# A change to a kernel

A Trainium2 kernel in Tile for eight cores. Each change is traced through the code before it is run; then its result is given, and at the end why.

## The reference

~~~python
import numpy as np
import jax
import jax.numpy as jnp
def _softmax(x, axis=-1):
    return jax.nn.softmax(x, axis=axis)
def _gelu(x):
    return jax.nn.gelu(x, approximate=True)
def _silu(x):
    return jax.nn.silu(x)
def _sigmoid(x):
    return jax.nn.sigmoid(x)
def _layernorm(x, axis=-1, eps=1e-05):
    m = jnp.mean(x, axis=axis, keepdims=True)
    v = jnp.var(x, axis=axis, keepdims=True)
    return (x - m) / jnp.sqrt(v + eps)
def _scatter_add(tgt, idx, src, axis=0):
    return tgt.at[idx].add(src)
def _segment_sum(src, seg, n):
    return jax.ops.segment_sum(src, seg, n)
kernel_name = 'mk_metaformer_d1_conv_nhwc512_r4_25d84a'
def setup_float32(seed: int=0):
    np.random.seed(seed)
    _w = jnp.asarray
    def _rec_inputs():
        import jax
        import jax.numpy as jnp
        _gk = jax.random.key(0)
        x = -0.0001538 + 1 * jax.random.normal(jax.random.fold_in(_gk, 1), (16, 16, 48, 128), jnp.float32)
        return x
    x = _rec_inputs()
    def _L0_conv_setup():
        import jax, jax.numpy as jnp
        import numpy as np
        import math
        H = 8
        MAX_POS = 48
        MAX_PART = 16
        def _rel_bias(table, L, max_len):
            b = table[max_len - L:max_len + L - 1]
            idx = jnp.arange(L)
            rel = idx[None, :] - idx[:, None] + (L - 1)
            return jnp.transpose(b[rel], (2, 0, 1))
        key = jax.random.key(0)
        ks = jax.random.split(key, 7)
        B, N, T, C = (16, 16, 48, 128)
        s = 0.02
        return {'x': jax.random.normal(ks[0], (B, N, T, C), jnp.float32), 'Wq': jax.random.normal(ks[1], (C, C), jnp.float32) * s, 'Wk': jax.random.normal(ks[2], (C, C), jnp.float32) * s, 'Wv': jax.random.normal(ks[3], (C, C), jnp.float32) * s, 'Wo': jax.random.normal(ks[4], (C, C), jnp.float32) * s, 'rel_pos_bias': jax.random.normal(ks[5], (2 * MAX_POS - 1, H), jnp.float32) * s, 'particle_rel_pos_bias': jax.random.normal(ks[6], (2 * MAX_PART - 1, H), jnp.float32) * s}
    _L0_conv_all = _L0_conv_setup()
    _L0_conv_in = {k: v for k, v in _L0_conv_all.items() if k in ('Wq', 'Wk', 'Wv', 'Wo', 'rel_pos_bias', 'particle_rel_pos_bias')}
    del _L0_conv_all
    def _L0_ffn_setup():
        import jax, jax.numpy as jnp
        import numpy as np
        K = 2
        key = jax.random.key(0)
        ks = jax.random.split(key, 6)
        B, T, d, E, dff = (2, 512, 128, 8, 512)
        x = jax.random.normal(ks[0], (B, T, d), dtype=jnp.float32)
        Wg = jax.random.normal(ks[1], (d, E), dtype=jnp.float32) * 0.02
        W1 = jax.random.normal(ks[2], (E, d, dff), dtype=jnp.float32) * 0.02
        b1 = jnp.zeros((E, dff), dtype=jnp.float32)
        W2 = jax.random.normal(ks[3], (E, dff, d), dtype=jnp.float32) * 0.02
        b2 = jnp.zeros((E, d), dtype=jnp.float32)
        return {'x': x, 'Wg': Wg, 'W1': W1, 'b1': b1, 'W2': W2, 'b2': b2}
    _L0_ffn_all = _L0_ffn_setup()
    _L0_ffn_in = {k: v for k, v in _L0_ffn_all.items() if k in ('Wg', 'W1', 'b1', 'W2', 'b2')}
    del _L0_ffn_all
    return {'x': x, 'L0_conv_Wq': _L0_conv_in['Wq'], 'L0_conv_Wk': _L0_conv_in['Wk'], 'L0_conv_Wv': _L0_conv_in['Wv'], 'L0_conv_Wo': _L0_conv_in['Wo'], 'L0_conv_rel_pos_bias': _L0_conv_in['rel_pos_bias'], 'L0_conv_particle_rel_pos_bias': _L0_conv_in['particle_rel_pos_bias'], 'L0_ffn_Wg': _L0_ffn_in['Wg'], 'L0_ffn_W1': _L0_ffn_in['W1'], 'L0_ffn_b1': _L0_ffn_in['b1'], 'L0_ffn_W2': _L0_ffn_in['W2'], 'L0_ffn_b2': _L0_ffn_in['b2']}
def reference_float32(x, L0_conv_Wq, L0_conv_Wk, L0_conv_Wv, L0_conv_Wo, L0_conv_rel_pos_bias, L0_conv_particle_rel_pos_bias, L0_ffn_Wg, L0_ffn_W1, L0_ffn_b1, L0_ffn_W2, L0_ffn_b2):
    import jax
    import jax.numpy as jnp
    def _L0_conv_ref(x, Wq, Wk, Wv, Wo, rel_pos_bias, particle_rel_pos_bias):
        import jax, jax.numpy as jnp
        import numpy as np
        import math
        H = 8
        MAX_POS = 48
        MAX_PART = 16
        def _rel_bias(table, L, max_len):
            b = table[max_len - L:max_len + L - 1]
            idx = jnp.arange(L)
            rel = idx[None, :] - idx[:, None] + (L - 1)
            return jnp.transpose(b[rel], (2, 0, 1))
        B, N, T, C = x.shape
        hd = C // H
        L = N * T
        xf = x.reshape(B, L, C)
        q = (xf @ Wq).reshape(B, L, H, hd).transpose(0, 2, 1, 3)
        k = (xf @ Wk).reshape(B, L, H, hd).transpose(0, 2, 1, 3)
        v = (xf @ Wv).reshape(B, L, H, hd).transpose(0, 2, 1, 3)
        att = jnp.einsum('bhqd,bhkd->bhqk', q, k) * (1.0 / math.sqrt(hd))
        att = att.reshape(B, H, N, T, N, T)
        bias_t = _rel_bias(rel_pos_bias, T, MAX_POS).reshape(1, H, 1, T, 1, T)
        bias_p = _rel_bias(particle_rel_pos_bias, N, MAX_PART).reshape(1, H, N, 1, N, 1)
        att = att + bias_t + bias_p
        causal = jnp.tril(jnp.ones((T, T), dtype=bool))
        att = jnp.where(causal[None, None, None, :, None, :], att, -jnp.inf)
        att = jax.nn.softmax(att.reshape(B, H, L, L), axis=-1)
        y = att @ v
        y = y.transpose(0, 2, 1, 3).reshape(B, L, C) @ Wo
        return y.reshape(B, N, T, C)
    def _L0_ffn_ref(x, Wg, W1, b1, W2, b2):
        import jax, jax.numpy as jnp
        import numpy as np
        K = 2
        logits = jnp.einsum('btd,de->bte', x, Wg)
        probs = jax.nn.softmax(logits, axis=-1)
        top_p, _top_i = jax.lax.top_k(probs, K)
        top_p = top_p / jnp.sum(top_p, axis=-1, keepdims=True)
        b2_sum = jnp.sum(b2, axis=0)
        out = jnp.zeros_like(x)
        for i in range(K):
            w_in = x * top_p[..., i:i + 1]
            h = jax.nn.gelu(jnp.einsum('btd,edf->ebtf', w_in, W1) + b1[:, None, None, :], approximate=False)
            out = out + jnp.einsum('ebtf,efd->btd', h, W2) + b2_sum
        return out
    def _gn(v, G=32, eps=1e-05):
        B_, H_, W_, C_ = v.shape
        g = v.reshape(B_, H_, W_, G, C_ // G)
        m = jnp.mean(g, axis=(1, 2, 4), keepdims=True)
        s = jnp.var(g, axis=(1, 2, 4), keepdims=True)
        return ((g - m) / jnp.sqrt(s + eps)).reshape(v.shape)
    def _ln_c(v, eps=1e-06):
        m = jnp.mean(v, axis=-1, keepdims=True)
        s = jnp.var(v, axis=-1, keepdims=True)
        return (v - m) / jnp.sqrt(s + eps)
    def _ln_t(v, eps=1e-05):
        m = jnp.mean(v, axis=-1, keepdims=True)
        s = jnp.var(v, axis=-1, keepdims=True)
        return (v - m) / jnp.sqrt(s + eps)
    def _to_tokens(v):
        B_, H_, W_, C_ = v.shape
        return v.reshape(B_, H_ * W_, C_)
    def _from_tokens(t, like):
        return t.reshape(like.shape)
    x = x + _L0_conv_ref(_ln_c(x), L0_conv_Wq, L0_conv_Wk, L0_conv_Wv, L0_conv_Wo, L0_conv_rel_pos_bias, L0_conv_particle_rel_pos_bias)
    t = _to_tokens(x)
    t = t + _L0_ffn_ref(_ln_t(t), L0_ffn_Wg, L0_ffn_W1, L0_ffn_b1, L0_ffn_W2, L0_ffn_b2)
    x = _from_tokens(t, x)
    return x
_drawn_inputs = setup_float32
def setup_float32(seed=0):
    import zlib
    import numpy as np
    out = dict(_drawn_inputs(seed))
    spreads = {'L0_ffn_b1': (0.0, 0.1), 'L0_ffn_b2': (0.0, 0.1)}
    factors = {'L0_conv_Wq': 8.0,
     'L0_conv_Wk': 8.0,
     'L0_conv_Wv': 8.0,
     'L0_conv_Wo': 8.0,
     'L0_conv_rel_pos_bias': 8.0,
     'L0_conv_particle_rel_pos_bias': 8.0,
     'L0_ffn_Wg': 8.0}
    for name, (base, spread) in spreads.items():
        noise = np.random.default_rng([zlib.crc32(name.encode()), seed]).standard_normal(out[name].shape)
        drawn = base * np.exp(spread * noise) if base else spread * noise
        out[name] = jnp.asarray(drawn.astype(out[name].dtype))
    for name, factor in factors.items():
        out[name] = (out[name] * factor).astype(out[name].dtype)
    return out
def setup_inputs():
    return {k: jnp.asarray(v).astype(jnp.bfloat16) for k, v in setup_float32(0).items()}
def reference(**inputs):
    out = reference_float32(**{k: v.astype(jnp.float32) for k, v in inputs.items()})
    return jax.tree.map(lambda v: v.astype(jnp.bfloat16), out)
~~~

## The kernel

This version passes the check below. Parts that the changes do not touch are left out, as marked.

~~~python
import math
import concourse.bass as bass
import concourse.tile as tile
from concourse import mybir
from concourse.masks import make_identity
BF = mybir.dt.bfloat16
F32 = mybir.dt.float32
ALU = mybir.AluOpType
ACTF = mybir.ActivationFunctionType
NB = 2
T, N, C = 48, 16, 128
L = T * N
TL, TG = 6, 8
NI = 12
MASK = -1.0e30
def input_shard_spec():
    return {"x": (("core_a", "core_b", "hbm"), None, None, None)}
def kernel(tc: tile.TileContext, ins: dict, outs: list) -> None:
    nc = tc.nc
    x, out = ins["x"], outs[0]
    Wq, Wk, Wv, Wo = (ins["L0_conv_" + n] for n in ("Wq", "Wk", "Wv", "Wo"))
    rel, prel = ins["L0_conv_rel_pos_bias"], ins["L0_conv_particle_rel_pos_bias"]
    Wg, W1, b1, W2, b2 = (ins["L0_ffn_" + n] for n in ("Wg", "W1", "b1", "W2", "b2"))
    from contextlib import ExitStack
    with ExitStack() as ctx:
# ... lines 26 to 32 left out
        def six_at(off):
            def view(shape, dtype=F32, name="six"):
                return ps_six.tile(shape, dtype, name=name, offset=4 * off)[:]
            return view
        m_count = [0]
        m_tags = [["m0", "m1"]]
        def m_tile(shape, dtype, name):
            m_count[0] += 1
            return ps_m.tile(shape, dtype, name=name, tag=m_tags[0][m_count[0] % len(m_tags[0])])
        halves = [True]
        def mm(out, lhsT, rhs, start=True, stop=True):
            for c0 in ((0, 64) if halves[0] else (0,)):
                c = slice(c0, c0 + 64) if halves[0] else slice(0, 128)
                nc.tensor.matmul(out[c], lhsT=lhsT[:, c], rhs=rhs, start=start, stop=stop, skip_group_check=True)
        def tp(out, in_, ident=None):
            ident = identity if ident is None else ident
            for c0 in ((0, 64) if halves[0] else (0,)):
                c = slice(c0, c0 + 64) if halves[0] else slice(0, 128)
                nc.tensor.transpose(out[c], in_[:, c], ident[:])
        ET = mybir.EngineType
        ctx.enter_context(tc.manual_schedule(engines={ET.PE, ET.Activation, ET.DVE, ET.Pool}))
        X = const.tile([128, NB, L], BF, name="X")
        def load_x(eng, b, c0=0, c1=TL * C):
            eng.dma_start(out=X[:, b, c0:c1], in_=x[b].rearrange("n (tg tl) c -> (n tg) (tl c)", tl=TL)[:, c0:c1])
        wq = const.tile([128, 128], BF, name="wq")
        wk = const.tile([128, 128], BF, name="wk")
        wv = const.tile([128, 128], BF, name="wv")
        Tt = const.tile([128, T, 8], BF, name="Tt")
        Pt = const.tile([128, N, 8], BF, name="Pt")
        ra, pa = rel[:, :], prel[:, :]
        def load_tables(eng, h0):
            eng.dma_start(out=Tt[h0 + 16:h0 + 64].rearrange("p t h -> p (t h)"),
                          in_=bass.AP(ra.tensor, ra.offset, [[8, 48], [1, 384]]))
            eng.dma_start(out=Pt[h0:h0 + 16].rearrange("p t h -> p (t h)"),
                          in_=bass.AP(pa.tensor, pa.offset, [[8, 16], [1, 128]]))
        load_x(nc.sync, 0, 0, 384)
        load_x(nc.sync, 0, 384, 768)
        eps1 = const.tile([128, 1], F32, name="eps1")
        Et = const.tile([128, T], BF, name="Et")
        En = const.tile([128, N], BF, name="En")
        maskc = const.tile([128, 4], F32, name="maskc")
# ... lines 74 to 76 left out
        warm = const.tile([128, 512], BF, name="warm")
# ... lines 78 to 86 left out
        woa = const.tile([128, 2, 128], BF, name="woa")
        wg = const.tile([128, 8], BF, name="wg")
        b2r = const.tile([128, 128], BF, name="b2r")
        w1 = const.tile([128, 8, 512], BF, name="w1")
        w1raw = const.tile([128, 8, 512], BF, name="w1raw")
        w1last = const.tile([128, 8, 512], BF, name="w1last")
        w2 = const.tile([128, 32, 128], BF, name="w2")
# ... lines 94 to 107 left out
        mhalf = const.tile([128, 6], F32, name="mhalf")
        ebase = const.tile([128, 6], F32, name="ebase")
        sel4 = const.tile([128, 4], BF, name="sel4")
        onec = const.tile([128, 1], BF, name="onec")
# ... lines 112 to 116 left out
        ident = identity = const.tile([128, 128], BF, name="ident")
        perm = const.tile([128, 128], BF, name="perm")
        def half_consts(h0):
            hs = slice(h0, h0 + 64)
            nc.gpsimd.affine_select(out=Et[hs], in_=Et[hs], pattern=[[1, T]],
                                    compare_op=ALU.is_equal, fill=0.0, base=-63, channel_multiplier=1)
            nc.gpsimd.affine_select(out=En[hs], in_=En[hs], pattern=[[1, N]],
                                    compare_op=ALU.is_equal, fill=0.0, base=-15, channel_multiplier=1)
        def head_mask(h0):
            m = maskc[h0:h0 + 64]
            nc.gpsimd.affine_select(out=m, in_=m, pattern=[[-16, 4]],
                                    compare_op=ALU.is_ge, fill=0.0, base=0, channel_multiplier=1)
            nc.gpsimd.affine_select(out=m, in_=m, pattern=[[16, 4]],
                                    compare_op=ALU.is_ge, fill=0.0, base=15, channel_multiplier=-1)
        def causal(h0):
            hs = slice(h0, h0 + 64)
            nc.gpsimd.affine_select(out=Tt[hs], in_=Tt[hs], pattern=[[-1, T], [0, 8]],
                                    compare_op=ALU.is_ge, fill=MASK, base=63, channel_multiplier=-1)
        QAt = [const.tile([128, 2, L], BF, name=f"qa{b}") for b in range(NB)]
        QA = [[QAt[b][:, g] for g in range(2)] for b in range(NB)]
        KBt = [const.tile([128, 2, 4, NI, 64], BF, name=f"kb{b}") for b in range(NB)]
        KB = [[KBt[b][:, g] for g in range(2)] for b in range(NB)]
        VB = [const.tile([128, NI, 4, 64], BF, name=f"vb{b}") for b in range(NB)]
        qrows = [slice(0, 64), slice(64, 128)]
        brows = [slice(64, 128), slice(0, 64)]
        def onehot_rows(copy, g, parts=(0, 1)):
            r = brows[g]
            o = QA[0][g][r].rearrange("p (t n) -> p t n", n=N)
            if 0 in parts:
                copy(out=o, in_=Et[r].unsqueeze(2).broadcast_to([64, T, N]))
            if 1 in parts:
                copy(out=o[0:16], in_=En[r][0:16].unsqueeze(1).broadcast_to([16, T, N]))
        def bias_rows(eng, g, i0, ni):
            r = brows[g]
            eng.tensor_tensor(
                out=KB[0][g][r, :, i0:i0 + ni, :].rearrange("p a i (tl n) -> p a (i tl) n", n=N),
                in0=Tt[r, 4 * i0:4 * (i0 + ni), 4 * g:4 * g + 4].rearrange("p t a -> p a t").unsqueeze(3).broadcast_to([64, 4, 4 * ni, N]),
                in1=Pt[r, :, 4 * g:4 * g + 4].rearrange("p n a -> p a n").unsqueeze(2).broadcast_to([64, 4, 4 * ni, N]),
                op=ALU.add)
        def vb_static(b, eng):
            for e_, i0 in zip(eng, (0, 6)):
                e_.memset(VB[b][:, i0:i0 + 6], 0.0)
        def vb_ones(b, eng):
            for a2 in range(2):
                eng.memset(VB[b][64 * a2:64 * a2 + 64, :, :, 32 * a2 + 16:32 * a2 + 17], 1.0)
        def ln_stats(src, tg, nt=TL):
            st = work.tile([128, nt, 6], F32, name="st", tag="st" + tg)
            mv = work.tile([128, nt, 2], F32, name="mv", tag="mv" + tg)
            for tl in range(nt):
                nc.vector.bn_stats(out=st[:, tl, :], in_=src[:, tl, :])
            for tl in range(nt):
                nc.vector.bn_aggr(out=mv[:, tl, :], in_=st[:, tl, :])
            return mv
        def ln_rstd(mv, eps, tg, nt=TL):
            rs = work.tile([128, nt], F32, name="rs", tag="rs" + tg)
            ve = work.tile([128, nt], F32, name="ve", tag="ve" + tg)
            nc.vector.tensor_scalar(out=ve[:], in0=mv[:, :, 1], scalar1=eps, scalar2=None, op0=ALU.add)
            nc.gpsimd.tensor_tensor(out=rs[:], in0=ve[:], in1=mhalf[:, 0:nt], op=ALU.pow)
            return rs
        def ln_apply(src, dst, mv, rs, tls=range(TL)):
            for tl in tls:
                nc.vector.tensor_scalar(out=dst[:, tl, :], in0=src[:, tl, :], scalar1=mv[:, tl, 0:1],
                                        scalar2=rs[:, tl:tl + 1], op0=ALU.subtract, op1=ALU.mult)
        def x_tok(b):
            return X[:, b, :].rearrange("p (tl c) -> p tl c", c=C)
        XT = [const.tile([128, L], BF, name=f"XT{b}") for b in range(NB)]
        kT = [const.tile([128, L], BF, name=f"kT{b}") for b in range(NB)]
        def make_xt(b, xn, after=None):
            pt = m_tile([128, TL, 128], BF, "pt")
            for tl in range(TL):
                tp(pt[:, tl, :], xn[:, tl, :], perm)
            if after is not None:
                after()
            xt_out(b, pt)
        def xt_out(b, pt):
            for h in range(2):
                nc.vector.tensor_copy(
                    XT[b][:].rearrange("c (tg tl n) -> c tl tg n", tl=TL, n=N)[:, :, 4 * h:4 * h + 4],
                    pt[:].rearrange("c tl (tg n) -> c tl tg n", n=N)[:, :, 4 * h:4 * h + 4])
        def proj(b, w, h, out=None):
            p = m_tile([128, 384], F32, "pj") if out is None else out
            mm(p, w, XT[b][:, 384 * h:384 * h + 384])
            return p
        def k_out(b, p, h, c0=0, c1=384):
            nc.vector.tensor_copy(kT[b][:, 384 * h + c0:384 * h + c1], p[:, c0:c1])
        def q_out(b, p, c0, n, g, eng):
            r = qrows[g]
            o, i = QA[b][g][r, c0:c0 + n], p[r, 0:n]
            if eng is nc.scalar:
                nc.scalar.mul(out=o, in_=i, mul=0.25)
            else:
                nc.vector.tensor_scalar(out=o, in0=i, scalar1=0.25, scalar2=None, op0=ALU.mult)
        def k_blocks(b, g, i0, ni, src=None, eng=nc.vector):
            r = qrows[g]
            for ua in range(4):
                src = kT[b] if src is None else src
                eng.tensor_scalar(out=KB[b][g][r, ua, i0:i0 + ni, :],
                                  in0=src[r, 64 * i0:64 * (i0 + ni)].rearrange("p (i k) -> p i k", k=64),
                                  scalar1=maskc[r, ua:ua + 1], scalar2=None, op0=ALU.mult)
        def v_proj(b, i0):
            pv = m_tile([128, 6, 4, 16], F32, "pv")
            for i in range(6):
                for a2 in range(2):
                    nc.tensor.matmul(pv[64 * a2:64 * a2 + 64, i], lhsT=XT[b][:, 64 * (i0 + i):64 * (i0 + i) + 64],
                                     rhs=wv[:].rearrange("c (p a e) -> c a p e", a=2, e=16)[:, a2],
                                     start=(i == 0), stop=(i == 5), skip_group_check=True)
            for a2 in range(2):
                r = slice(64 * a2, 64 * a2 + 64)
                nc.vector.tensor_copy(VB[b][r, i0:i0 + 6, :, 32 * a2:32 * a2 + 16], pv[r])
        last_exp = [None]
        NOSYNC = mybir.DependencyInfo(mybir.DependencyClass.NoSync, mybir.DependencyReason.DATA)
        pieces = []
        pos = 0
        for i in range(NI):
            for u in range(2):
                q = 64 * i
                while q < L:
                    n = min(512 - pos % 512, (512 if q < 512 else L) - q)
                    pieces.append((pos, n, i, u, q))
                    pos += n
                    q += n
# ... lines 238 to 240 left out
        for t0 in range(0, total, 1024):
# ... lines 242 to 244 left out
            while any(lists):
                av += [l.pop(0) for l in lists if l]
            ptiles.append((t0, min(1024, total - t0), mine, av))
        for tile_ in ptiles:
            for pc in tile_[3]:
                key = (pc[3], pc[4] >= 512)
                first_k.setdefault(key, pc)
                last_k[key] = pc
        lo_end = max(j for j, t_ in enumerate(ptiles) for pc in t_[3] if pc[4] < 512)
        s_count = [0]
        def s_step(b, g, tile_):
            t0, w, mine, _ = tile_
            S = six_at(1024 * (s_count[0] % 2))([128, 1024])
            s_count[0] += 1
            P = ppool.tile([128, 1024], BF, name="P")
            for (p, n, i, u, q) in mine:
                for a2 in range(2):
                    rows = slice(64 * a2, 64 * a2 + 64)
                    nc.tensor.matmul(S[rows, p - t0:p - t0 + n], lhsT=KB[b][g][:, 2 * u + a2, i, :],
                                     rhs=QA[b][g][:, q:q + n], start=True, stop=True)
            last_exp[0] = nc.scalar.activation(out=P[:, :w], in_=S[:, :w], func=ACTF.Exp)
            return P
        def av_step(b, g, tile_, P, accs):
            t0, w, _, av = tile_
            for pc in av:
                p, n, i, u, q = pc
                hi = q >= 512
                q0 = q - 512 * hi
                nc.tensor.matmul(accs[hi][64 * u:64 * u + 64, q0:q0 + n], lhsT=VB[b][:, i, 2 * g + u, :],
                                     rhs=P[:, p - t0:p - t0 + n], start=first_k[(u, hi)] is pc,
                                     stop=last_k[(u, hi)] is pc, skip_group_check=True)
        YSt = [const.tile([128, 2, L], BF, name=f"ys{b}") for b in range(NB)]
        YS = [[YSt[b][:, g] for g in range(2)] for b in range(NB)]
        def attention_stream(order, stages):
            slots = [(b, g, j) for (b, g) in order for j in range(len(ptiles))]
            accs = {}
            pend = []
            def flush():
                b, g, j, P = pend.pop(0)
                if j == 0:
                    accs[(b, g)] = [six_at(2048)([128, 512]), six_at(2560)([128, 256])]
                a = accs[(b, g)]
                av_step(b, g, ptiles[j], P, a)
                if j == lo_end:
                    nc.vector.tensor_copy(YS[b][g][:, 0:512], a[0])
                if j == len(ptiles) - 1:
                    nc.vector.tensor_copy(YS[b][g][:, 512:768], a[1])
            for k, (b, g, j) in enumerate(slots):
                P = s_step(b, g, ptiles[j])
                pend.append((b, g, j, P))
                while len(pend) > (2 if k > 5 else 3) and not (pend[0][2] == 0 and len(pend) == 3 and k > 5):
                    flush()
                for f in stages.get(k, ()):
                    f()
            while pend:
                flush()
        flag = const.tile([1, NB], mybir.dt.int32, name="flag")
        okc = const.tile([128, NB], F32, name="okc")
        okb = const.tile([128, NB], BF, name="okb")
        SAFE = float(48 * 128)
        def check(b, lt):
            lf = lt[:].rearrange("p g j a -> p (g j a)")
            ge = work.tile([128, 48], F32, name="ge")
            nc.vector.tensor_scalar(out=ge[:], in0=lf, scalar1=1e-25, scalar2=None, op0=ALU.is_ge)
            ok = work.tile([128, 48], F32, name="ok")
            nc.vector.scalar_tensor_tensor(out=ok[:], in0=lf, scalar=1e30, in1=ge[:],
                                           op0=ALU.is_le, op1=ALU.mult, accum_out=okc[:, b:b + 1])
            nc.vector.tensor_copy(okb[:, b:b + 1], okc[:, b:b + 1])
        def count_bad(b):
            pc = m_tile([64, 1], F32, "pc")
            nc.tensor.matmul(pc[:], lhsT=okb[:, b:b + 1].broadcast_to([128, 64]), rhs=onec[:], start=True, stop=True)
            nc.vector.tensor_scalar(out=flag[:, b:b + 1], in0=pc[0:1], scalar1=-1.0, scalar2=SAFE, op0=ALU.mult, op1=ALU.add)
        selh = const.tile([4, 4, 64], BF, name="selh")
        def make_selh():
            nc.gpsimd.memset(selh[:], 1.0)
            nc.gpsimd.affine_select(out=selh[:], in_=selh[:], pattern=[[-1, 4], [0, 64]], compare_op=ALU.is_equal,
                                    fill=0.0, base=0, channel_multiplier=1)
        def attention_with_max(b, s_tile, acc_tile):
            kg = w1raw[:, 0:6, :].rearrange("p e f -> p (e f)").rearrange("p (a i k) -> p a i k", a=4, i=NI)
            vg = w1last[:, 0:3, :].rearrange("p e f -> p (e f)").rearrange("p (i g k) -> p i g k", i=NI, g=1)
            qg = w1last[:, 3:5, :].rearrange("p e f -> p (e f)")[:, 0:L].unsqueeze(1)
            with tc.For_i(0, 2, 1) as g:
                nc.vector.tensor_copy(qg, QAt[b][:, bass.ds(g, 1), :])
                nc.vector.tensor_copy(kg.rearrange("p a i k -> p (a i k)").unsqueeze(1),
                                      KBt[b][:].rearrange("p g a i k -> p g (a i k)")[:, bass.ds(g, 1), :])
                nc.vector.tensor_copy(vg, VB[b][:].rearrange("p i (g u) k -> p i g (u k)", u=2)[:, :, bass.ds(g, 1), :])
                mx = const.tile([128, 6, 4], F32, name="mx", tag="mx")
                nc.vector.memset(mx[:], -3.0e38)
                with tc.For_i(0, NI, 1) as i:
                    for j in range(6):
                        sp = s_tile([128, 4, 64], F32, "sp")
                        nc.tensor.matmul(sp[:], lhsT=qg[:, 0, 128 * j:128 * j + 128],
                                         rhs=kg[:, :, bass.ds(i, 1), :].rearrange("p a i k -> p a (i k)"),
                                         start=True, stop=True)
                        m1 = work.tile([128, 4], F32, name="m1")
                        nc.vector.tensor_reduce(out=m1[:], in_=sp[:], axis=mybir.AxisListType.X, op=ALU.max)
                        nc.vector.tensor_tensor(out=mx[:, j, :], in0=mx[:, j, :], in1=m1[:], op=ALU.max)
                nm = work.tile([128, 6, 4], BF, name="nm")
                nc.vector.tensor_scalar(out=nm[:], in0=mx[:], scalar1=-1.0, scalar2=None, op0=ALU.mult)
                pn = s_tile([4, L], BF, "pn")
                for j in range(6):
                    nc.tensor.transpose(pn[:, 128 * j:128 * j + 128], nm[:, j, :], ident[:])
                nmt = const.tile([4, L], BF, name="nmt", tag="nmt")
                nc.vector.tensor_copy(nmt[:], pn[:])
                ya = const.tile([128, L], F32, name="ya", tag="ya")
                nc.vector.memset(ya[:], 0.0)
                with tc.For_i(0, NI, 1) as i:
                    kbi = work.tile([128, 4, 64], BF, name="kbi")
                    nc.vector.tensor_copy(kbi[:], kg[:, :, bass.ds(i, 1), :].rearrange("p a i k -> p a (i k)"))
                    vbi = work.tile([128, 128], BF, name="vbi")
                    nc.vector.tensor_copy(vbi[:], vg[:, bass.ds(i, 1), 0, :].rearrange("p i k -> p (i k)"))
                    for q0 in (0, 384):
                        acc = acc_tile([128, 512], F32, "gacc")
                        for u in range(2):
                            S = s_tile([128, 512], F32, "fS")
                            P = work.tile([128, 384], BF, name="fP")
                            SS = work.tile([128, 384], F32, name="fSS")
                            nc.tensor.matmul(S[:, 0:384], lhsT=kbi[:, 2 * u:2 * u + 2, :].rearrange("p a k -> p (a k)"),
                                             rhs=qg[:, 0, q0:q0 + 384], start=True, stop=False)
                            nc.tensor.matmul(S[:, 0:384], lhsT=selh[:, 2 * u:2 * u + 2, :].rearrange("p a k -> p (a k)"),
                                             rhs=nmt[:, q0:q0 + 384], start=False, stop=True)
                            nc.vector.tensor_copy(SS[:], S[:, 0:384])
                            nc.scalar.activation(out=P[:], in_=SS[:], func=ACTF.Exp)
                            nc.tensor.matmul(acc[64 * u:64 * u + 64, 0:384], lhsT=vbi[:, 64 * u:64 * u + 64],
                                             rhs=P[:], start=True, stop=True, skip_group_check=True)
                        nc.vector.tensor_tensor(out=ya[:, q0:q0 + 384], in0=ya[:, q0:q0 + 384], in1=acc[:, 0:384], op=ALU.add)
                nc.vector.tensor_copy(YSt[b][:, bass.ds(g, 1), :].rearrange("p g l -> p (g l)"), ya[:])
        X1B = const.tile([128, NB, TL, C], F32, name="X1B")
        b2b = const.tile([128, 128], F32, name="b2b")
        two = const.tile([128, 128], BF, name="two")
        def b2_sum():
            pb2 = m_tile([128, 128], F32, "pb2")
            mm(pb2, two, b2r[:])
            nc.vector.tensor_copy(b2b[:], pb2[:])
        def fold_w1(e):
            nc.gpsimd.tensor_tensor(out=w1[:, e, :], in0=w1raw[:, e, :], in1=w1last[:, e, :], op=ALU.subtract)
            if e == 7:
                nc.sync.dma_start(out=w1[127:128], in_=b1[:, :].unsqueeze(0))
        tiles = [(b, tl) for b in range(NB) for tl in range(TL)]
        sizes = [2, 3, 3, 2, 1, 1]
        chunks = [tiles[sum(sizes[:k]):sum(sizes[:k + 1])] for k in range(len(sizes))]
        XA = [const.tile([128, C], F32, name=f"xa{h}") for h in range(2)]
        WT = [const.tile([128, 2, n, 128], BF, name=f"wt{c}") for c, n in enumerate(sizes)]
        RXs = [const.tile([128, 2, 6, 4, 32], BF, name=f"rx{b}") for b in range(NB)]
        Rs = {}
        def normalizers(b, s_tile=m_tile):
            lt = s_tile([128, 2, 6, 4], F32, "lt")
            for g in range(2):
                for j in range(6):
                    mm(lt[:, g, j, :], YS[b][g][:, 128 * j:128 * j + 128], sel4[:])
            check(b, lt)
            R = work.tile([128, 2, 6, 4], BF, name="R")
            with nc.allow_low_precision("softmax normalizer in bf16"):
                nc.vector.reciprocal(out=R[:], in_=lt[:])
            Rs[b] = R
        def spread(b):
            for g in range(2):
                nc.vector.tensor_copy(RXs[b][:, g], Rs[b][:, g].unsqueeze(3).broadcast_to([128, 6, 4, 32]))
        def fallback(b, s_tile, acc_tile):
            bad = nc.values_load(flag[0:1, b:b + 1], min_val=0, max_val=int(SAFE))
            with tc.If(bad > 0, preferred_fallthrough_block=False):
                was, halves[0] = halves[0], False
                attention_with_max(b, s_tile, acc_tile)
                normalizers(b, s_tile)
                spread(b)
                halves[0] = was
                if b == 1:
                    nc.scalar.activation(out=junk[:, 1:2], in_=eps1[:], func=ACTF.Gelu)
        onesr = const.tile([1, 1024], BF, name="onesr")
        def ones_rows():
            for c, n in enumerate(sizes):
                nc.sync.dma_start(out=WT[c][127:128].rearrange("p k j t -> p (k j t)"), in_=onesr[:, 0:256 * n])
        YN = [[const.tile([128, L], BF, name=f"yn{b}{g}") for g in range(2)] for b in range(NB)]
        def post_norm(b, waits):
            waits = iter(waits)
            for g in range(2):
                for j0 in (0, 3):
                    rb = m_tile([128, 384], F32, "rb")
                    for j in range(3):
                        mm(rb[:, 128 * j:128 * j + 128], RXs[b][:, g, j0 + j].rearrange("p a e -> p (a e)"), ident[:])
                    cs = slice(128 * j0, 128 * j0 + 384)
                    hv = lambda ap: ap.rearrange("p (tg tl n) -> p tg tl n", tl=TL, n=N)
                    nc.vector.tensor_tensor(
                        out=YN[b][g][:].rearrange("p (tl n tg) -> p tg tl n", tl=TL, n=N)[:, 4 * (j0 // 3):4 * (j0 // 3) + 4],
                        in0=hv(YS[b][g][:, cs]), in1=hv(rb[:]), op=ALU.mult)
                    yield next(waits)
        def post_tiles(b, tl0, nt, on_act):
            X1 = work.tile([128, nt, C], F32, name="X1")
# ... lines 433 to 445 left out
            nc.gpsimd.tensor_tensor(out=X1B[:, b, tl0:tl0 + nt], in0=X1[:],
                                    in1=b2b[:].unsqueeze(1).broadcast_to([128, nt, C]), op=ALU.add)
            yield 3 if on_act or b == 0 else 2
            xn2 = work.tile([128, nt, C], BF, name="xn2")
            ln_apply(X1, xn2, mv, rs, range(nt))
            yield 2 if nt > 2 else 1
            pt = m_tile([128, nt, 128], BF, "pt2")
            for j in range(nt):
                tp(pt[:, j, :], xn2[:, j, :])
            XT2 = work.tile([128, nt, 128], BF, name="XT2")
# ... lines 456 to 460 left out
            m8 = work.tile([128, nt, 8], F32, name="m8")
            for j in range(nt):
                nc.vector.max(out=m8[:, j, :], in_=pg[:, j, :])
            d = work.tile([128, nt], F32, name="d")
            nc.vector.tensor_tensor(out=d[:], in0=m8[:, :, 1], in1=m8[:, :, 0], op=ALU.subtract)
            e = work.tile([128, nt], F32, name="e")
            if on_act:
                nc.scalar.activation(out=e[:], in_=d[:], func=ACTF.Exp)
            else:
                nc.gpsimd.tensor_tensor(out=e[:], in0=ebase[:, 0:nt], in1=d[:], op=ALU.pow)
                yield 2
            pp = work.tile([128, nt], F32, name="pp")
            nc.vector.tensor_scalar(out=d[:], in0=e[:], scalar1=1.0, scalar2=None, op0=ALU.add)
            nc.vector.reciprocal(out=pp[:], in_=d[:])
            wx = work.tile([128, nt, C], BF, name="wx")
            for j in range(nt):
                nc.vector.tensor_scalar(out=wx[:, j, :], in0=xn2[:, j, :], scalar1=pp[:, j:j + 1], scalar2=None, op0=ALU.mult)
            yield 2 if nt > 2 else 1
            pw = m_tile([128, nt, 128], BF, "pw")
            for j in range(nt):
# ... lines 481 to 490 left out
            for c, ch in enumerate(chunks):
                js = [j for j, (bb, tl) in enumerate(ch) if bb == b and tl0 <= tl < tl0 + nt]
                if js and not last2:
                    j, n, o = js[0], len(js), ch[js[0]][1] - tl0
                    nc.vector.tensor_copy(WT[c][0:127, 0, j:j + n, :], pw[0:127, o:o + n, :])
                    nc.vector.tensor_tensor(out=WT[c][0:127, 1, j:j + n, :], in0=XT2[0:127, o:o + n, :],
                                            in1=WT[c][0:127, 0, j:j + n, :], op=ALU.subtract)
            yield 1
        def chain(*gens):
            for g_ in gens:
                yield from g_
        def stepper(gen):
            wait = [0]
            def step():
                if wait[0] > 0:
                    wait[0] -= 1
                if wait[0] == 0:
                    wait[0] = next(gen, 10 ** 9)
            return step
        def out_chunk(c, acc):
            ch, nt = chunks[c], sizes[c]
            if c >= 4:
                return out_half(c - 4, acc)
            runs = []
            for j, (b, tl) in enumerate(ch):
                if runs and runs[-1][1] == b:
                    runs[-1][3] += 1
                else:
                    runs.append([j, b, tl, 1])
            O = const.tile([128, nt, C], BF, name=f"O{c}")
            for j, b, tl, n in runs:
                nc.vector.tensor_tensor(out=O[:, j:j + n, :], in0=acc[:, j:j + n, :],
                                        in1=X1B[:, b, tl:tl + n, :], op=ALU.add)
            every = const.tile([128, 8, nt, C], BF, name=f"every{c}")
            ev = every[:].rearrange("p r j c -> p r (j c)")
            with tc.collective(replica_groups=[list(range(8))], shared_outs=[every[:]], sems=1) as cc:
                (recv,) = cc.sems
                cc.remote_dma_broadcast_einops(ev, O[:].rearrange("p j c -> p (j c)"), remote_sem=recv, repeat="R p f -> S p R f")
                cc.wait_inc(recv, 16, acquire=[every[:]])
            for j, b, tl, n in runs:
                ov = out[:, :, :, :].rearrange("(r b) n (tg tl) c -> b (n tg) r tl c", b=2, tl=TL)[b]
                nc.sync.dma_start(out=ov[:, :, tl:tl + n, :].rearrange("p r tl c -> p r (tl c)"),
                                  in_=every[:, :, j:j + n, :].rearrange("p r j c -> p r (j c)"))
        def out_half(h, acc):
            O = const.tile([128, C], BF, name=f"Oh{h}")
            nc.vector.tensor_tensor(out=O[:], in0=acc[:, 0, :], in1=XA[h][:], op=ALU.add)
            every = const.tile([64, 8, 2, C], BF, name=f"everyh{h}")
            ev = every[:].rearrange("p r t c -> p r (t c)")
            with tc.collective(replica_groups=[list(range(8))], shared_outs=[every[:]], sems=1) as cc:
                (recv,) = cc.sems
                cc.remote_dma_broadcast_einops(ev, O[:], remote_sem=recv, repeat="R (t p) f -> S p R (t f)", sizes={"t": 2})
                cc.wait_inc(recv, 16, acquire=[every[:]])
            ov = out[:, :, :, :].rearrange("(r b) n (tg tl) c -> b (n tg) r tl c", b=2, tl=TL)[1]
            nc.sync.dma_start(out=ov[64 * h:64 * h + 64, :, 4:6, :].rearrange("p r tl c -> p r (tl c)"), in_=ev)
        K_CHECK = 14
        WIDE = 16
        LAG = 4
        def ffn_stream(pre_check, guard, stages, pools):
            segs = [(c, h) for c in range(len(sizes)) for h in range(32)]
            units = []
            for cnt in [2] * 16 + [2] * 32 + [3] * 10 + [4] + [6] * 9 + [4, 3, 1]:
                units.append(segs[:cnt])
                segs = segs[cnt:]
            assert not segs
            cols = [[0] for _ in units]
            for k, u in enumerate(units):
                for c, h in u:
                    cols[k].append(cols[k][-1] + 256 * sizes[c])
            n = len(units)
            accs = {}
            Hs, HSs = {}, {}
            switched = [False]
            def front(k):
                G = pools(k)([128, cols[k][-1]], F32, "G")
                for i, (c, h) in enumerate(units[k]):
                    wv_ = WT[c][:].rearrange("p k j t -> p (k j t)")
                    q, q2 = cols[k][i:i + 2]
                    while q < q2:
                        q1 = min(512 * (q // 512 + 1), q2)
                        nc.tensor.matmul(G[:, q:q1], lhsT=w1f[:, 128 * h:128 * h + 128],
                                         rhs=wv_[:, q - cols[k][i]:q1 - cols[k][i]], start=True, stop=True, skip_group_check=True)
                        q = q1
                return nc.scalar.activation(out=Hs[k][:], in_=G[:], func=ACTF.Gelu)
            def middle(k):
                if k == n - 1:
                    return
                for c in sorted({c for c, h in units[k]}):
                    mine = [i for i, (c_, h) in enumerate(units[k]) if c_ == c]
                    q, q2, w = cols[k][mine[0]], cols[k][mine[-1] + 1], 128 * sizes[c]
                    hv = Hs[k][:, q:q2].rearrange("p (h k t) -> p h k t", k=2, t=w)
                    nc.vector.tensor_tensor(out=HSs[k][:, q // 2:q2 // 2].rearrange("p (h t) -> p h t", t=w),
                                            in0=hv[:, :, 0, :], in1=hv[:, :, 1, :], op=ALU.add)
            def back(k):
                for s_, (c, h) in enumerate(units[k]):
                    nt = sizes[c]
                    if h == 0:
                        accs[c] = ps_m.tile([128, nt, 128], F32, name="facc", tag="m0" if c % 2 else "m1")
                        was, m_tags[0] = m_tags[0], ["m1" if c % 2 else "m0"]
                        switched[0] = was != m_tags[0]
                    for j in range(nt):
                        q = cols[k][s_] + 128 * j
                        q_sum = cols[k][s_] // 2 + 128 * j
                        terms = ([Hs[k][:, q:q + 128], Hs[k][:, q + 128 * nt:q + 128 * nt + 128]] if k == n - 1
                                 else [HSs[k][:, q_sum:q_sum + 128]])
                        for i, t in enumerate(terms):
                            nc.tensor.matmul(accs[c][:, j, :], lhsT=t, rhs=w2[:, h, :], start=(h == 0 and j == 0),
                                             stop=(h == 31 and j == nt - 1 and i == len(terms) - 1), skip_group_check=True)
                    if h == 31:
                        out_chunk(c, accs[c])
            for k in range(n + LAG):
                if k < n:
                    Hs[k] = hpool.tile([128, cols[k][-1]], BF, name="H", offset=2048 * (k % 4) if k < WIDE else 3072 * ((k - WIDE) % 3))
                    gi = front(k)
                    if k == 0:
                        tc.add_manual_dep(gi.ins, last_exp[0].ins.name, NOSYNC, reason="one table switch")
                if 0 <= k - 2 < n:
                    HSs[k - 2] = spool.tile([128, cols[k - 2][-1] // 2], BF, name="HS",
                                             offset=(1024 if k - 2 < WIDE else 1536) * ((k - 2) % 4))
                    middle(k - 2)
                if 0 <= k - LAG < n:
                    back(k - LAG)
                if k < len(pre_check):
                    pre_check[k]()
                if k == K_CHECK:
                    guard()
                for k0, step in stages:
                    if k >= k0 and not switched[0]:
                        step()
                switched[0] = False
        junk = work.tile([128, 2], F32, name="junk")
        nc.scalar.activation(out=junk[:, 0:1], in_=eps1[:], func=ACTF.Sqrt)
        half_consts(64)
        half_consts(0)
        head_mask(0)
        nc.gpsimd.memset(perm[:], 1.0)
        nc.gpsimd.affine_select(out=perm[:].rearrange("p (tg n) -> p tg n", n=N), in_=perm[:].rearrange("p (tg n) -> p tg n", n=N),
                                pattern=[[-1, TG], [-8, N]], compare_op=ALU.is_equal, fill=0.0, base=0, channel_multiplier=1)
        vb_static(0, (nc.vector, nc.gpsimd))
        causal(64)
        bias_rows(nc.gpsimd, 0, 0, 4)
        fill_ps = six_at(1024)([128, 256])
        def warm_up(k, n=256):
            for _ in range(k):
                nc.tensor.matmul(fill_ps[:, 0:n], lhsT=warm[:, 0:128], rhs=warm[:, 0:n], start=True, stop=True)
        warm_up(76, 72)
        onehot_rows(nc.scalar.copy, 0)
        onehot_rows(nc.vector.tensor_copy, 1, (0,))
        xn0 = work.tile([128, TL, C], BF, name="xn", tag="xn")
        sd0 = work.tile([128, TL], F32, name="sd0")
        rs0 = work.tile([128, TL], F32, name="rs0")
        nm0 = work.tile([128, 2], F32, name="nm0")
        mv0 = []
        for h in range(2):
            hs = slice(3 * h, 3 * h + 3)
            mv0.append(ln_stats(x_tok(0)[:, hs], f"0{h}", 3))
            nc.scalar.activation(out=sd0[:, hs], in_=mv0[h][:, :, 1], func=ACTF.Sqrt, bias=eps1[:, 0:1])
        for h in range(2):
            hs = slice(3 * h, 3 * h + 3)
            last = 3 * h + 2
            nc.vector.reciprocal(out=rs0[:, hs], in_=sd0[:, hs])
            nc.vector.scalar_tensor_tensor(out=nm0[:, h:h + 1], in0=mv0[h][:, 2, 0:1], scalar=-1.0,
# ... lines 652 to 659 left out
        vb_ones(0, nc.vector)
        make_xt(0, xn0, after=lambda: warm_up(1))
        pq0 = six_at(2048)([128, 384])
        pq1 = six_at(2560)([128, 384])
        proj(0, wq, 0, out=pq0)
        pk0 = proj(0, wk, 0)
# ... lines 666 to 682 left out
        def static_b1():
            for g in range(2):
                nc.sync.dma_start(out=QA[1][g][brows[g]], in_=QA[0][g][brows[g]])
                nc.sync.dma_start(out=KB[1][g][brows[g]], in_=KB[0][g][brows[g]])
        def pool_consts():
            nc.gpsimd.memset(ident[:], 1.0)
            nc.gpsimd.affine_select(out=ident[:], in_=ident[:], pattern=[[-1, 128]], compare_op=ALU.is_equal,
                                    fill=0.0, base=0, channel_multiplier=1)
            nc.gpsimd.affine_select(out=sel4[:], in_=sel4[:], pattern=[[-32, 4]],
                                    compare_op=ALU.is_equal, fill=0.0, base=-16, channel_multiplier=1)
            nc.gpsimd.memset(two[:], 2.0)
            nc.gpsimd.memset(onesr[:], 1.0)
            make_selh()
        st = {}
        def b1_xn(tls):
            if "xn" not in st:
                st["xn"] = work.tile([128, TL, C], BF, name="xn", tag="xn")
            ln_apply(x_tok(1), st["xn"], st["mv"], st["rs"], tls)
        def b1_xt(h):
            if h == 0:
                st["pt"] = m_tile([128, TL, 128], BF, "pt")
            for tl in range(3 * h, 3 * h + 3):
                tp(st["pt"][:, tl, :], st["xn"][:, tl, :], perm)
            if h == 1:
                xt_out(1, st["pt"])
        def b1_stats():
            mv = ln_stats(x_tok(1), "a")
            st.update(mv=mv, rs=ln_rstd(mv, 1e-6, "a"))
        def b1_q(h):
            p = proj(1, wq, h)
            for g in range(2):
                q_out(1, p, 384 * h, 384, g, nc.vector)
        step0 = stepper(chain(post_norm(0, (1, 1, 1, 2)), post_tiles(0, 0, 4, True)))
        slots = {
            0: [lambda: k_blocks(0, 0, 2, 4), lambda: q_out(0, pq0, 0, 384, 1, nc.vector)],
            1: [lambda: v_proj(0, 0)],
            2: [lambda: k_out(0, pk1, 1), lambda: k_blocks(0, 0, 6, 6)],
            3: [lambda: v_proj(0, 6)],
            4: [lambda: bias_rows(nc.vector, 1, 0, 3), lambda: k_blocks(0, 1, 0, 3)],
            5: [b1_stats, pool_consts, lambda: (vb_static(1, (nc.gpsimd, nc.gpsimd)), vb_ones(1, nc.gpsimd))],
            6: [lambda: bias_rows(nc.vector, 1, 3, 3), lambda: k_blocks(0, 1, 3, 3)],
            8: [lambda: b1_xn(range(0, 3))],
            9: [lambda: b1_xn(range(3, 6))],
            11: [lambda: b1_xt(0)],
            12: [lambda: b1_xt(1), lambda: k_blocks(0, 1, 6, 6), static_b1, ones_rows],
            13: [lambda: k_out(1, proj(1, wk, 0), 0), lambda: k_blocks(1, 0, 0, 6)],
            14: [lambda: k_out(1, proj(1, wk, 1), 1), lambda: k_blocks(1, 0, 6, 6, eng=nc.gpsimd)],
            15: [lambda: b1_q(0)],
            16: [lambda: b1_q(1)],
            18: [lambda: v_proj(1, 0)],
            19: [lambda: v_proj(1, 6)],
            20: [b2_sum],
        }
        for e in range(8):
            slots.setdefault(20 + e, []).append(lambda e=e: fold_w1(e))
        slots.setdefault(22, []).append(lambda: normalizers(0))
        slots.setdefault(23, []).extend([lambda: count_bad(0), lambda: spread(0)])
        def tagged(pool, tag):
            return lambda shape, dtype, name: pool.tile(shape, dtype, name=name, tag=tag)
        slots.setdefault(24, []).append(lambda: fallback(0, tagged(ps_m, "m1"), tagged(ps_m, "m0")))
        for k in range(25, 40):
            slots.setdefault(k, []).append(step0)
        slots[27].append(lambda: k_blocks(1, 1, 0, 6))
        slots[28].append(lambda: k_blocks(1, 1, 6, 6))
        attention_stream([(0, 0), (0, 1), (1, 0), (1, 1)], slots)
        for _ in range(12):
            step0()
        halves[0] = False
        m_tags[0] = ["m0"]
        def g_tile(k):
            if k < WIDE:
                return six_at(1024 * (k % 3))
            return six_at(1536 * ((k + 1) % 2))
        step1 = stepper(chain(post_norm(1, (2, 1, 1, 1)), *[post_tiles(1, t0, 2, False) for t0 in (0, 2, 4)]))
        ffn_stream([lambda: None] * 9 + [lambda: normalizers(1), lambda: None, lambda: None, lambda: (count_bad(1), spread(1))],
                   lambda: fallback(1, tagged(ps_m, "m0"), six_at(2048)),
                   [(3, stepper(post_tiles(0, 4, 2, False))), (K_CHECK + 1, step1)], g_tile)
~~~

## The check

Each version is built for the chip and then run in the instruction-level simulator with its race detector on. The run must end, and the outputs must be finite and agree with the reference within bounds. A version can fail by a data race, a semaphore race, a deadlock, NaN or inf, wrong values, a read of memory that it has not written, or a refusal by the build. The simulator fills memory that was never written with NaN and refuses most reads of bytes that still belong to an earlier tile. Tile gives a tile its slot at its first write; tiles of one tag take their slots in the order in which the code first writes them, while other ready work may be reordered; a deadlock over slots is found when the kernel is built.

## Change 1, to the kernel above

~~~diff
--- before.py
+++ after.py
@@ -307,7 +307,7 @@
             ge = work.tile([128, 48], F32, name="ge")
             nc.vector.tensor_scalar(out=ge[:], in0=lf, scalar1=1e-25, scalar2=None, op0=ALU.is_ge)
             ok = work.tile([128, 48], F32, name="ok")
-            nc.vector.scalar_tensor_tensor(out=ok[:], in0=lf, scalar=1e30, in1=ge[:],
+            nc.vector.scalar_tensor_tensor(out=ok[:], in0=lf, scalar=1e-3, in1=ge[:],
                                            op0=ALU.is_le, op1=ALU.mult, accum_out=okc[:, b:b + 1])
             nc.vector.tensor_copy(okb[:, b:b + 1], okc[:, b:b + 1])
         def count_bad(b):
~~~

### Trace

1. The diff has one hunk, in `check`: the upper bound of the validity test becomes `scalar=1e-3` instead of `1e30`. It touches `ok`, the accumulator output `okc[:, b:b+1]`, then `okb`, `flag` and the branch in `fallback`. No tile, tag, bank, semaphore, shape or index changes.

2. Is the operand legal? `nc.vector.scalar_tensor_tensor(out=ok[:], in0=lf, scalar=1e-3, in1=ge[:], ...)` still has one PSUM tensor (`lf`) and one SBUF tensor (`ge`). The Trainium skill's VectorE scalar-operand text calls an instruction immediate fp32, and 1e-3 is an ordinary fp32 value. The instruction stream is the same, so slots and build order do not move. This closes.

3. Which values does it now accept? `lt` holds softmax denominators: `YS` rows picked by `sel4`, fed by the column that `vb_ones` sets to 1.0. Each is a sum of `exp(score)` over at least the 16 keys of time 0 and at most 768 keys. Scores of moderate size give sums of tens or hundreds. To lie at or below 1e-3, every unmasked score of a query would have to be below about -9.6, which cannot hold for all 48*128 entries. So `ok` is 0 nearly everywhere and `okc` is about 0.

4. `count_bad` gives `flag = -count + SAFE`, which is 6144 for a count of 0. `values_load(... min_val=0, max_val=int(SAFE))` admits 6144, so no bound is broken. `tc.If(bad > 0)` is therefore taken for b=0 and b=1. Before the change the bound was 1e30, so ordinary sums skipped the branch.

5. Is the fallback merely a slower correct path? Its scores are shifted by the maxima: `selh` times `nmt` adds the bf16 negative maximum, and the same `P` feeds the numerator and the ones column, so rounding of the maximum cancels. A masked score of about -1e30 gives exp 0. `ya` accumulates over i=0..11 in both halves q0=0 and 384, and `YSt[b]` is rewritten for g=0 and 1. `normalizers` and `spread` then rerun, with sums near 1 or above. Its repeated `check` rewrites `okc` and `okb`, but `flag` is not reread. The attention result looks sound.

6. Where does its scratch live? `kg = w1raw[:, 0:6, :]`: 6*512 = 3072 elements, equal to 4*12*64, so `w1raw` experts 0 through 5 are overwritten completely. `vg` covers `w1last[:, 0:3]` (1536 = 12*128), and `qg` covers 768 elements of `w1last[:, 3:5]`. Have all readers of these bytes finished?

7. Readers are `fold_w1(e)`, which runs on gpsimd: `in0=w1raw[:, e, :], in1=w1last[:, e, :]`. They are placed by `slots.setdefault(20 + e, [])`. First, e=0 is at slot 20; e=4 is at slot 24; last, e=7 is at slot 27. `fallback(0, ...)` is appended to slot 24 after `fold_w1(4)`. Piece columns total 2*(12*768-64*66)=9984, giving 10 ptiles and 40 slots, so slots 24 and 25 both exist.

8. Hence folds 0 to 4 precede the fallback, and `fold_w1(5)` at slot 25 follows it. Pool is in `manual_schedule`, so its code order stays. Tile's dependency tracking makes fold 5 wait for the writes of `kg`; that orders the read after the overwrite rather than preventing it. Folds 6 and 7 read untouched parts. No printed line reloads `w1raw[:, 5]`. `late_loads` is partly unseen, but no printed slot between 24 and 25 calls it.

9. What does fold 5 read? After g=1, flat elements 2560..3071 of `kg` are head a=3, i=4..11. Rows 64:128 hold masked keys; rows 0:64 hold the bias copied from `KB[0][1]`, and may include MASK entries of about -1e30 (the `causal(0)` call is not printed). `w1[:, 5]` becomes this minus `w1last[:, 5]`, which is not expert 5's weights. Even without mask entries the values are foreign.

10. NaN, or finite? With -1e30 entries, G reaches about 1e31, GELU stays below the fp32 and bf16 range, and multiplication by `w2` and addition remain finite. Expert 5 contributes to every token, so every output is hit.

11. The second fallback runs at `K_CHECK`, after all folds, so its scratch use is harmless. A race is not indicated: the same tiles carry tracked dependencies. Ranking: expert 5's corrupted weights are certain once the branch for b=0 is taken, and the branch is certain with these denominators. An inf from huge activations is a lesser possibility. The forecast is finite wrong outputs.

Verdict before the run: it gives wrong values (chance of passing: 6 in 100).

### Result

The version gave wrong values.

~~~text
AssertionError: relative error 7.171830e+29 > 2e-2
assert 7.171830276225465e+29 < 0.02
~~~

## Trying a fix

Steps 6 to 9 found it: `fold_w1(5)` at slot 25 reads `w1raw[:, 5]` after `kg` overwrote it at slot 24. MASK entries of -1.0e30 among the foreign weights fit the error 7.171830e+29. The repair moves that fold before `fallback(0, ...)`, keeping the bound 1e-3.

~~~diff
--- before.py
+++ after.py
@@ -735,5 +735,5 @@
         }
         for e in range(8):
-            slots.setdefault(20 + e, []).append(lambda e=e: fold_w1(e))
+            slots.setdefault(24 if e == 5 else 20 + e, []).append(lambda e=e: fold_w1(e))
         slots.setdefault(22, []).append(lambda: normalizers(0))
         slots.setdefault(23, []).extend([lambda: count_bad(0), lambda: spread(0)])
~~~

Folds 0 to 5 now precede `fallback(0, ...)`, and folds 6 and 7 read experts outside `kg`, `vg` and `qg`. The vector writes of `kg` wait for fold 5. No tile or space is added. Remaining risks are a weight load issued in unseen lines and a precision or arithmetic error in the fallback that the huge value hid. The printed loop arithmetic looks sound, so a pass is likely. Chance of passing: 88 in 100.

The patched version passed the check.

The run confirms that issuing fold 5 before the arm restores correct values with the bound 1e-3 kept (not run on a chip). The patch cures the fault. It gives up only the one slot by which fold 5 could trail the arm. Folds 6 and 7 read nothing that the scratch covers, so no other fold needs moving. The run does not show which values made the error so large; that `MASK` entries did so rests on the unprinted `causal(0)` call.

## Why change 1 failed

The deciding rule comes from the code: a slice lent as scratch must have had the last reader of its old data, unless it is loaded again before that reader. In the original kernel the late fold was harmless only because 1e30 kept ordinary sums out of the arm.

A chip would be harmed too (not run): the order is the program's own, and tracked dependencies merely put the read after the overwrite.

The trace in hindsight. The forecast was right, and by the true cause. Steps 7 to 9 decided it. Step 3 is false in "every unmasked score of a query would have to be below about -9.6": a sum of at most 1e-3 needs each score at or below ln(1e-3), about -6.9, and -9.7 is the figure for 16 equal scores. Its conclusion stands. Step 9 left open whether `MASK` entries reach rows 0:64, since `causal(0)` is not printed; the error near 1e30 makes that likely. Step 8 calls `late_loads` "partly unseen", but the name stands nowhere in the printed code; the patched version moves one fold ahead of the fallback and touches no load, which supports the rest of the step. Steps 5 and 11 held the fallback's attention result sound and its second use harmless, and the patched version, still with 1e-3, agrees.

To carry over. When a change makes a rarely taken branch run, list the live buffers the branch borrows as scratch and check that every reader that needs the old data of an overwritten slice is issued before the branch, or that the slice is loaded again before that reader. Dependency tracking orders a late read but does not give it the old data.
